# A change to a kernel

A Trainium2 kernel in raw Bass. Each change is traced through the code before it is run; then its result is given, and at the end why.

## The inputs

From the reference program:

~~~python
kernel_name = 'mk_conv_attn_hybrid_d4_conv_nchw128_5daa79'
~~~

The reference program's inputs, by name, type and shape:

~~~text
x: float32 [4, 128, 48, 48]
L0_conv_ln1_g: float32 [128]
L0_conv_ln1_b: float32 [128]
L0_conv_in_proj_w: float32 [512, 128]
L0_conv_conv_w: float32 [256, 1, 3, 3]
L0_conv_conv_b: float32 [256]
L0_conv_x_proj_w: float32 [4, 40, 256]
L0_conv_dt_w: float32 [4, 256, 8]
L0_conv_dt_b: float32 [4, 256]
L0_conv_A_logs: float32 [4, 256, 16]
L0_conv_Ds: float32 [4, 256]
L0_conv_outn_g: float32 [256]
L0_conv_outn_b: float32 [256]
L0_conv_out_proj_w: float32 [128, 256]
L1_conv_w_off: float32 [27, 128, 3, 3]
L1_conv_b_off: float32 [27]
L1_conv_weight: float32 [128, 128, 3, 3]
L1_conv_gamma: float32 [128]
L1_conv_beta: float32 [128]
L1_conv_run_mean: float32 [128]
L1_conv_run_var: float32 [128]
L2_attn_tok_W: float32 [128, 128]
L2_attn_tok_b: float32 [128]
L2_attn_ln1_g: float32 [8, 128]
L2_attn_ln1_b: float32 [8, 128]
L2_attn_Wq: float32 [8, 128, 128]
L2_attn_bq: float32 [8, 128]
L2_attn_Wk: float32 [8, 128, 128]
L2_attn_bk: float32 [8, 128]
L2_attn_Wv: float32 [8, 128, 128]
L2_attn_bv: float32 [8, 128]
L2_attn_Wo: float32 [8, 128, 128]
L2_attn_bo: float32 [8, 128]
L2_attn_ln2_g: float32 [8, 128]
L2_attn_ln2_b: float32 [8, 128]
L2_attn_W1: float32 [8, 128, 512]
L2_attn_b1: float32 [8, 512]
L2_attn_W2: float32 [8, 512, 128]
L2_attn_b2: float32 [8, 128]
L2_attn_proj: float32 [8, 44, 16]
L2_attn_enc_lin_W: float32 [128, 10]
L2_attn_enc_lin_b: float32 [10]
L2_attn_dec_lin_W: float32 [10, 128]
L2_attn_dec_lin_b: float32 [128]
L2_ffn_gate_w: float32 [64, 128]
L2_ffn_gate_b: float32 [64]
L2_ffn_weight1: float32 [64, 129, 512]
L2_ffn_weight2: float32 [64, 513, 128]
L3_attn_qkv_w: float32 [384, 128]
L3_attn_qkv_b: float32 [384]
L3_attn_out_w: float32 [128, 128]
L3_attn_out_b: float32 [128]
L3_ffn_gate_w: float32 [64, 128]
L3_ffn_gate_b: float32 [64]
L3_ffn_weight1: float32 [64, 129, 512]
L3_ffn_weight2: float32 [64, 513, 128]
~~~

## The kernel

This version passes the check below. Parts that the changes do not touch are left out, as marked.

~~~python
import numpy as np
import concourse.bass as bass
from concourse import mybir
from contextlib import ExitStack
F32 = mybir.dt.float32
BF16 = mybir.dt.bfloat16
I32 = mybir.dt.int32
U32 = mybir.dt.uint32
ALU = mybir.AluOpType
ACT = mybir.ActivationFunctionType
AX = mybir.AxisListType
TABLE = "natural_log_exp_and_others"
B, C, HH, WW = 4, 128, 48, 48
# ... lines 14 to 28 left out
    def put(self, kind, *key):
        self.total[kind] = self.total.get(kind, 0) + 1
        self.rank[kind, key] = self.total[kind]
        self.order.append((kind, key))
    def upto(self, kind, *key):
        return self.rank[kind, key]
# ... lines 35 to 39 left out
    def __init__(self, ph, cost, hop=.2):
        self.ph, self.cost, self.hop = ph, cost, hop
# ... lines 42 to 44 left out
        return (kind, key) in self.ready
    def put(self, kind, *key, us=None):
        self.ph.put(kind, *key)
        engine, usual = self.cost[kind]
        self.free[engine] = max(self.now[0], self.free[engine]) + (usual if us is None else us)
        self.now[0] = self.ready[kind, key] = self.free[engine] + self.hop
# ... lines 51 to 82 left out
def layer0(nc, A, X, K):
    ph = Phase(nc, "a")
    S, upto = ph.sem, ph.upto
    N, CS, BP = 16, 480, 256
# ... lines 87 to 92 left out
    col = ph.sb("col", [128, 2 + 2 * (1 + 9 + 4 + 2)])
# ... lines 94 to 100 left out
    sel = ph.sb("sel", [96, 32], BF16)
# ... lines 102 to 139 left out
    NU, UB = len(units), 20
    G = NU * N
# ... lines 142 to 160 left out
    def edge(t, g, other=False):
# ... lines 162 to 165 left out
    banks, freed, bank = [((), k) for k in range(8)], {}, {}
    crowded = [False]
# ... lines 168 to 170 left out
        crowded[0] = True
    def take(kind, *key):
        while not banks or crowded[0]:
            yield
        crowded[0] = True
        freed[kind, key], bank[kind, key] = banks.pop(0)
        ph.put(kind, *key)
    def give(taker, *signals):
        banks.append((signals, bank[taker]))
    def one_by_one(*jobs):
        for job in jobs:
            yield from job
# ... lines 183 to 224 left out
    def norm(b, c, halves=one_by_one):
# ... lines 226 to 230 left out
        give(("f_var", (b, c)), ("f_ln", 5 * b + c + 1))
# ... lines 232 to 234 left out
        give(("f_centre", (b, c)), ("f_norm", 5 * b + c + 1))
        yield
        yield from halves(front_in(b, 0, c), front_in(b, 1, c))
    def gate(b, c, halves=one_by_one):
        yield from halves(front_z(b, 0, c), front_z(b, 1, c))
        ph.put("z_store", b, c)
    def convs(b, c, halves=one_by_one):
        yield from halves(conv(b, 0, c), conv(b, 1, c))
    def front(b, first=0):
        for c in range(first, 5):
            yield from norm(b, c)
            yield from gate(b, c)
            if c > first:
# ... lines 248 to 254 stand in the diff
            yield from take("b_centre", k)
            yield
            yield from take("b_var", k)
            yield
            ph.put("b_rstd", k)
            give(("b_var", (k,)), ("b_ln", k + 1))
            yield
            yield
            ph.put("b_norm", k)
            give(("b_centre", (k,)), ("b_norm", k + 1))
            yield
            yield from take("b_out", k)
            yield
            ph.put("b_res", k)
            give(("b_out", (k,)), ("b_res", k + 1))
            yield
    def proj(u):
# ... lines 272 to 282 left out
        give(("px", (u,)), ("px_low", u + 1))
        yield
        for h in range(2):
            k = 2 * u + h
            yield from take("dt", u, h)
            crowded[0] = False
# ... lines 289 to 292 left out
            yield
            yield
# ... lines 295 to 300 stand in the diff
        if k // 9 < B - 1:
            return UB * (k // 9 + 1) - 1
        return NU - 1 - piece_of(k) * BP // CS
# ... lines 304 to 309 stand in the diff
        yield from convs(0, 0, both)
        yield from proj(0)
# ... lines 312 to 333 left out
    drain(first_maps())
# ... lines 335 to 345 left out
    for g in range(G):
# ... lines 347 to 365 left out
        if (g + AHEAD) % 2:
            p = (g + AHEAD) // 2 + NB
            if p < G // 2:
                while ("b_store", (2 * p // N,)) not in ph.rank:
                    crowded[0] = False
# ... lines 371 to 373 left out
        crowded[0] = n in (8, 10)
        next(nxt, None)
        while n == N - AHEAD - 1 and next(nxt, "end") != "end":
            crowded[0] = False
            further()
        for k in range(6 if u == 0 and not ready_for(1) else 4 if not ready_for(4) else 2 if u < 4 or UB <= u and u % UB < 5 and n % 2 else 1):
            crowded[0] = crowded[0] and ready_for(1) and k != (1 if ready_for(4) else 2)
            further()
    ph.put("c_spread", G - 1)
    ph.put("add", G - 2)
    ph.put("hc", G - 1)
    ph.put("add", G - 1)
    ph.put("y_out", NU - 1)
# ... lines 387 to 392 stand in the diff
        return places[bank[kind, key]]
    def silu_bank(what, key):
# ... lines 395 to 399 left out
    def piece(c):
        return slice(piece_of(c) * BP, piece_of(c) * BP + BP)
    def wait_lent(eng, place):
        for name, value in lent[place]:
            eng.wait_ge(S(name), value)
    with nc.Block() as block:
        @block.sync
        def _(sy):
            for dst, src in ((w_is[:, :], A["a_in"]), (col[:, :], A["a_col"]), (sel0[:, :], A["sel0"]),
                             (al[:, :, :, :], A["a_al"]), (w_x[:, :, :, :], A["a_x"]), (w_dt[:, :, :], A["a_dt"]),
                             (w_ob[:, :, :], A["a_o"])):
                sy.dma_start(dst, src).then_inc(S("load"), 16)
            for b in range(1, B):
                sy.dma_start(X[:, b * L:(b + 1) * L], A["x"][b]).then_inc(S("rest"), 16)
            for kind, key in ph.order:
# ... lines 415 to 419 left out
                elif kind == "b_centre":
# ... lines 421 to 424 left out
                    if k:
                        sy.wait_ge(S("b_out"), k)
                        sy.wait_ge(S("b_gate"), k)
                    sy.dma_start(szi, sz_dram[b, :, :, piece(k)]).then_inc(S("szi"), 16)
# ... lines 429 to 443 left out
        def _(pe):
# ... lines 445 to 450 left out
            pe.wait_ge(S("load"), 112)
# ... lines 452 to 455 left out
            for kind, key in ph.order:
# ... lines 457 to 459 left out
                if kind == "f_centre":
# ... lines 461 to 463 left out
                    mm(wait_bank(kind, key)[:, 0:CHUNK[c][1]], K["cj128"], xs(b, c)).then_inc(S(kind), 1)
                elif kind == "f_var":
# ... lines 466 to 468 left out
                    mm(p[:, 0:CHUNK[c][1]], K["j128"], sqf[:, 0:CHUNK[c][1]]).then_inc(S(kind), 1)
# ... lines 470 to 478 left out
                elif kind == "conv":
# ... lines 480 to 486 left out
                    for t in range(t0, min(t0 + 2, 9)):
                        dy, dx = t // 3, t % 3
# ... lines 489 to 500 left out
                elif kind == "b_var":
# ... lines 502 to 505 left out
                    mm(p[:, 0:BP], K["j256"], sq[:, 1, :], False, True).then_inc(S(kind), 1)
# ... lines 507 to 546 left out
                elif kind == "c_spread":
# ... lines 548 to 551 left out
                    if g:
                        pe.wait_ge(S("hc"), g)
# ... lines 554 to 557 left out
                elif kind == "add":
# ... lines 559 to 565 left out
                    pe.wait_ge(S("hc"), g + 1)
# ... lines 567 to 581 left out
        def _(v):
            steps = 0
            def chained(ins):
                nonlocal steps
                steps += 1
                ins.then_inc(S("chain"), 1)
                v.wait_ge(S("chain"), steps)
            v.memset(fb[96:105, :], 1.0).then_inc(S("padded"), 1)
            v.memset(less1[:, :], -1.0).then_inc(S("padded"), 1)
            v.wait_ge(S("load"), 112)
            v.tensor_copy(sel[:, :], sel0[:, 0:32]).then_inc(S("made"), 1)
            v.tensor_copy(nsel[:, :], sel0[0:64, 32:128]).then_inc(S("made"), 1)
            v.wait_ge(S("in_bias"), 1)
            v.tensor_scalar(w_is[:, :], w_is[:, :], lng, None, ALU.mult).then_inc(S("made"), 1)
            v.tensor_scalar(cj256[:, :], ident, -1.0 / 256, None, ALU.add).then_inc(S("made"), 1)
            v.tensor_scalar(nj256[:, :], K["j256"], -1.0, None, ALU.mult).then_inc(S("made"), 1)
            for h in range(2):
                v.tensor_scalar(w_og[:, h, :], w_ob[:, h, :], og[:, h, :], None, ALU.mult).then_inc(S("made"), 1)
                v.wait_ge(S("made"), 6 + 13 * h)
                v.tensor_scalar(w_ob[:, h, :], w_ob[:, h, :], ob[:, h, :], None, ALU.mult).then_inc(S("made"), 1)
                v.tensor_scalar(nbias[:, h:h + 1], convb[:, h, :], -1.0, None, ALU.mult).then_inc(S("made"), 1)
                for t in range(9):
                    v.tensor_scalar(cdiag[:, h, t, :], ident, convw[:, h, t:t + 1], None, ALU.mult).then_inc(S("made"), 1)
                chained(v.tensor_reduce(dsum[:, h:h + 1], Ds[:, h, :], AX.X, ALU.add))
                v.tensor_scalar(ddiag[:, h, :], ident, dsum[:, h:h + 1], None, ALU.mult).then_inc(S("made"), 1)
            chained(v.tensor_copy(bin_[:, :], pC[:, 1:8:2]))
            v.tensor_scalar(nbias[:, 2:4], bin_[:, 2:4], -1.0, None, ALU.mult).then_inc(S("made"), 1)
            v.wait_ge(S("a_exp"), 1)
            v.tensor_scalar(al[:, :, :, :], al[:, :, :, :], -1.0, None, ALU.mult).then_inc(S("made"), 1)
            v.wait_ge(S("made"), 5 + 2 * 13 + 2)
            v.wait_ge(S("padded"), 3)
            v.sem_inc(S("prepared"), 1)
            for kind, key in ph.order:
# ... lines 615 to 628 left out
                elif kind == "b_norm":
                    k = key[0]
                    v.wait_ge(S("b_rstd"), k + 1)
                    if k:
                        v.wait_ge(S("b_out"), k)
                    if k % 9 == 0:
                        v.wait_ge(S("z_stored"), 80 * min(k // 9 + 2, B))
                    v.tensor_tensor(t1, taken("b_centre", key).rearrange("p (j c) -> p j c", j=2),
                                    rs[:, 0:BP].unsqueeze(1).broadcast_to([128, 2, BP]), ALU.mult).then_inc(S(kind), 1)
                elif kind == "b_res":
                    k = key[0]
                    x = X[:, k // 9 * L:(k // 9 + 1) * L][:, piece(k)]
                    v.wait_ge(S("b_out"), k + 1)
                    v.tensor_tensor(x, x, taken("b_out", key)[:, 0:BP], ALU.add).then_inc(S(kind), 1)
# ... lines 643 to 651 left out
                elif kind == "hc":
# ... lines 653 to 656 left out
                    v.wait_ge(S("scan"), g + 1)
                    v.tensor_tensor(inner(H[:, g % NH, :], g), inner(H[:, g % NH, :], g),
                                    pC[:, 0:z].unsqueeze(1).broadcast_to([128, 2, z]), ALU.mult).then_inc(S(kind), 1)
            v.wait_ge(S("b_res"), 9 * B)
        @block.scalar
        def _(s):
            s.preload_act_table_set(TABLE)
            s.wait_ge(S("load"), 112)
            s.activation(al[:, :, :, :], al[:, :, :, :], ACT.Exp).then_inc(S("a_exp"), 1)
            prepared = False
            for kind, key in ph.order:
# ... lines 668 to 675 left out
                elif kind == "f_rstd":
# ... lines 677 to 681 left out
                    if b >= 2 and c == 0:
                        s.wait_ge(S("b_norm"), 9 * (b - 1))
                    s.activation(rs[:, 0:z], taken("f_var", key)[:, 0:z], ACT.Ln, bias=K["eps5"]).then_inc(S("f_ln"), 1)
                    s.wait_ge(S("f_ln"), k + 1)
                    s.activation(rs[:, 0:z], rs[:, 0:z], ACT.Exp, scale=-0.5).then_inc(S(kind), 1)
                elif kind == "in_out":
# ... lines 688 to 693 left out
                    s.activation(xpad[:, h, 1 + r0:1 + r0 + nr, 1:49], flat(taken("in", key)[:, 0:z]), ACT.Identity,
                                 bias=bin_[:, h:h + 1]).then_inc(S(kind), 1)
                elif kind == "si_exp":
# ... lines 697 to 703 left out
                    else:
# ... lines 705 to 707 left out
                        if b >= 2 and c == 0:
                            s.wait_ge(S("b_out"), 9 * (b - 1))
                    s.activation(silu_buf(what, b, h, c), silu_bank(what, (b, h, c))[:, 0:z], ACT.Exp,
                                 bias=nbias[:, h:h + 1] if what == "conv" else nbias[:, 2 + h:3 + h],
# ... lines 712 to 718 left out
                elif kind == "b_centre":
                    k = key[0]
                    s.wait_ge(S("b_centre"), k + 1)
                    s.activation(sq[:, :, :], taken(kind, key).rearrange("p (j c) -> p j c", j=2),
                                 ACT.Square).then_inc(S("b_square"), 1)
                elif kind == "b_rstd":
                    k = key[0]
                    s.wait_ge(S("b_var"), k + 1)
                    if k:
                        s.wait_ge(S("b_norm"), k)
                    if k % 9 == 0:
                        s.wait_ge(S("z"), 10 * min(k // 9 + 2, B))
                    s.activation(rs[:, 0:BP], taken("b_var", key)[:, 0:BP], ACT.Ln, bias=K["eps5"]).then_inc(S("b_ln"), 1)
                    s.wait_ge(S("b_ln"), k + 1)
# ... lines 733 to 763 left out
                elif kind == "sp_exp":
# ... lines 765 to 771 left out
                    s.activation(sp[:, 1, 0:z], sp[:, 0, 0:z], ACT.Identity, bias=K["one"]).then_inc(S("sp_more"), 1)
                elif kind == "sp_ln":
# ... lines 774 to 776 left out
                    s.activation(sp[:, 1, 0:z], sp[:, 1, 0:z], ACT.Identity, bias=less1[:, :]).then_inc(S("sp_round"), 1)
# ... lines 778 to 780 left out
                    s.activation(delta[:, u % 2, h, 0:z], sp[:, 0, 0:z], ACT.Ln, bias=K["one"]).then_inc(S(kind), 1)
# ... lines 782 to 787 left out
                elif kind == "dbu":
                    g = key[0]
                    u, n = divmod(g, N)
                    if g >= ND:
                        s.wait_ge(S("scan"), g - ND + 1)
# ... lines 793 to 798 left out
                elif kind == "exp":
# ... lines 800 to 805 left out
                    for h in ((0, 1), (1, 0))[g % 2]:
                        k = g % 2 + h
                        if k == 1 and g:
                            s.wait_ge(S("scan"), g)
                        elif g >= 2:
                            s.wait_ge(S("scan"), g - 1)
                        else:
                            wait_lent(s, 2 + k)
                        if g % (5 * N) < 2 and not (d and h):
                            at = 511 if d else 0 if h else 511 - CS
                            s.activation(pA[:, k, at:at + 1], K["one"], ACT.Copy, scale=0.0).then_inc(S("parted"), 1)
# ... lines 817 to 819 left out
                elif kind == "carry":
                    g = key[0]
                    u, n = divmod(g, N)
                    s.wait_ge(S("scan"), g + 1)
                    if g >= N:
                        s.wait_ge(S("joined"), g + 1)
                    s.activation(carry[:, :, n], edge(H[:, g % NH, :], g, True), ACT.Copy).then_inc(S(kind), 1)
                elif kind == "y_out":
# ... lines 828 to 831 left out
                    if b and u % UB < 5:
                        s.wait_ge(S("b_centre"), 9 * (b - 1) + -(-(at + z) // BP))
# ... lines 834 to 836 left out
        def _(g):
            g.memset(xpad[:, :, :, :], 0.0).then_inc(S("padded"), 1)
            for kind, key in ph.order:
# ... lines 840 to 843 left out
                elif kind == "b_norm":
                    k = key[0]
                    g.wait_ge(S("b_norm"), k + 1)
                    g.wait_ge(S("szi"), 16 * (k + 1))
                    g.tensor_tensor(t1, t1, szi, ALU.mult).then_inc(S("b_gate"), 1)
                elif kind == "sp_ln":
# ... lines 850 to 852 left out
                    g.tensor_tensor(sp[:, 1, 0:z], sp[:, 0, 0:z], sp[:, 1, 0:z], ALU.subtract).then_inc(S("sp_rest"), 1)
# ... lines 854 to 866 left out
                elif kind == "dbu":
# ... lines 868 to 870 left out
                    if i >= ND:
                        g.wait_ge(S("scan"), i - ND + 1)
# ... lines 873 to 879 left out
def layer1(nc, A, X, K):
    ph = Phase(nc, "b")
    S, upto = ph.sem, ph.upto
    NT, NG = L // 128, 5
    ident = K["ident"]
    tab = [nc.dram_tensor(f"b_tab{b}", (49 * 49, 512), F32, kind="Internal").ap() for b in range(B)]
    tv = [t.rearrange("(y x) (q c) -> y x q c", y=49, q=4) for t in tab]
    w_off = ph.sb("w_off", [128, 9, 32])
    w_c = ph.sb("w_c", [128, 9, 128])
    col = ph.sb("col", [128, 4])
    boff = ph.sb("boff", [128, 1])
    base = ph.sb("base", [128, 2, NT * 9])
    zero = ph.sb("zero", [49, 256])
    xpad = ph.sb("xpad", [128, 50, 50])
    TT = ph.sb("TT", [48, 48, 128])
# ... lines 895 to 901 left out
    bn = ph.sb("bn", [128, 3])
# ... lines 903 to 912 left out
        return x[:, c * 27:(c + k) * 27].rearrange("p (k t n) -> p k t n", k=k, t=3)
    def pieces(b):
# ... lines 915 to 921 stand in the diff
        ahead = pieces(b + 1) if b + 1 < B else []
        for j in range(NT):
            ph.put("sample", b, j)
            for piece in ahead[j:12:12] + ahead[12 + j:13 + j]:
                ph.put(*piece)
# ... lines 927 to 932 left out
    place = {piece: u % 2 for u, piece in enumerate(ring)}
    def wait_ring(eng, kind, key):
        u = ring.index((kind, key))
# ... lines 936 to 964 stand in the diff
                    n = b * NT + j
                    for t in range(9):
# ... lines 967 to 969 left out
                            out=gath[:, n % NG, t, :], out_offset=None, in_=tab[b],
                            in_offset=bass.IndirectOffsetOnAxis(ap=idx[:, b % 2, j * 9 + t:j * 9 + t + 1], axis=0)
# ... lines 972 to 978 stand in the diff
                    wait_ring(pe, kind, key)
                    for r in range(4):
                        c0 = b * L + (r4 * 4 + r) * 48
                        m = pe.transpose(pS[0:48, place[kind, key], r * 128:(r + 1) * 128], X[:, c0:c0 + 48], ident)
                    m.then_inc(S("rows"), 1)
                elif kind == "offset":
# ... lines 985 to 990 stand in the diff
                            pe.wait_ge(S("mask_exp"), 2 * b)
                    if u and t_end == 2:
                        pe.wait_ge(S("offset_out"), u)
                    for t in range(t_end - 2, t_end + 1):
                        dy, dx = t // 3, t % 3
                        for k in range(4 if r == 0 else 2):
                            y = 8 * (4 * r + k) + dy
                            m = pe.matmul(pF[32 * k:32 * k + 32, 0:CH].rearrange("p (a b) -> p a b", b=48), w_off[:, t, :],
                                          xpad[:, y:y + 8, dx:dx + 48], start=t == 0, stop=t == 8, skip_group_check=True)
# ... lines 1000 to 1034 left out
        def _(v):
            steps = 0
            def chained(ins):
                nonlocal steps
                steps += 1
                ins.then_inc(S("chain"), 1)
                v.wait_ge(S("chain"), steps)
# ... lines 1042 to 1052 stand in the diff
                    bb = b % 2
                    w = [wt[:, n, :] for n in range(10)]
                    if part == 0:
                        v.wait_ge(S("offset_turned"), b + 1)
                        for a in range(2):
                            for p, c, k in turned:
                                chained(v.tensor_tensor(tiled(w[a], c, k), tiled(base[:, a, :], c, k),
                                                        p[:, :, :, 9 * a:9 * a + 9], ALU.add))
                        v.sem_inc(S("places"), 1)
                    if part == 3:
                        v.wait_ge(S("mask_exp"), 2 * b + 2)
                        chained(v.tensor_scalar(w[9], w[9], 1.0, None, ALU.add))
                        chained(v.reciprocal(w[9], w[9]))
                    for a in {1: (0,), 2: (1,)}.get(part, ()):
                        p, f, c_, hi, lo = w[a], w[2 + a], w[4], w[5 + a], w[7 + a]
                        chained(v.tensor_scalar(p, p, -3.0, 51.0, ALU.max, ALU.min))
                        chained(v.tensor_copy(ti[:, :], p))
                        chained(v.tensor_copy(f, ti[:, :]))
                        chained(v.tensor_tensor(c_, f, p, ALU.is_gt))
                        chained(v.tensor_tensor(f, f, c_, ALU.subtract))
                        chained(v.tensor_tensor(p, p, f, ALU.subtract))
                        chained(v.tensor_scalar(hi, f, -1.0, None, ALU.is_ge))
                        chained(v.scalar_tensor_tensor(out=hi, in0=f, scalar=47.0, in1=hi, op0=ALU.is_le, op1=ALU.mult))
                        chained(v.tensor_scalar(f, f, -1.0, 47.0, ALU.max, ALU.min))
                        chained(v.tensor_tensor(lo, hi, p, ALU.mult))
                        chained(v.tensor_tensor(hi, hi, lo, ALU.subtract))
                    if part < 3:
                        continue
                    chained(v.tensor_tensor(w[6], w[6], w[9], ALU.mult))
                    chained(v.tensor_tensor(w[8], w[8], w[9], ALU.mult))
                    for q in range(4):
                        chained(v.tensor_tensor(wq[:, bb, :, q], w[5 + 2 * (q // 2)], w[6 + 2 * (q % 2)], ALU.mult))
                    chained(v.tensor_scalar(w[4], w[2], 49.0, 50.0, ALU.mult, ALU.add))
                    if b >= 2:
# ... lines 1087 to 1092 stand in the diff
                    g = gath[:, n % NG, :, :]
                    def weigh(k, q2, out):
# ... lines 1095 to 1110 left out
        @block.scalar
        def _(s):
# ... lines 1113 to 1121 stand in the diff
                    u = 12 * b + r4
                    s.wait_ge(S("rows"), u + 1)
                    if b and r4 == 0:
# ... lines 1125 to 1130 stand in the diff
                        s.wait_ge(S("offset"), 2 * b)
                    else:
# ... lines 1133 to 1135 left out
                elif kind == "offset" and key[2] == 8:
                    b, r, _ = key
                    z = 128 if r == 0 else 64
# ... lines 1139 to 1150 stand in the diff
                    s.wait_ge(S("index"), b + 1)
                    if n:
# ... lines 1153 to 1164 left out
                elif kind == "conv":
# ... lines 1166 to 1169 left out
                    if n == 0:
                        s.wait_ge(S("bn"), 1)
                    s.activation(X[:, c0:c0 + 128], pO[:, 0:128], ACT.Relu, scale=bn[:, 0:1],
                                 bias=bn[:, 2:3]).then_inc(S("conv_out"), 1)
            s.wait_ge(S("conv_out"), B * NT)
    ph.close()
def layer2a(nc, A, X, K):
    ph = Phase(nc, "c")
    S, upto = ph.sem, ph.upto
    EPS, STEPS, WC = 1e-4, 8 * B, 1624
# ... lines 1180 to 1184 left out
    pick = ph.sb("pick", [128, 88], BF16)
# ... lines 1186 to 1194 left out
    be = ph.sb("be", [128, 2, 9])
# ... lines 1196 to 1199 left out
    G = ph.sb("G", [128, 2, 4, CH])
# ... lines 1201 to 1223 left out
    mask, sel, less = (kon[:, k, :] for k in range(3))
# ... lines 1225 to 1237 left out
    def bias(n, j):
# ... lines 1239 to 1259 left out
    rank, banks, kept, freed, bank, jobs = [0], [(0.0, j, ()) for j in range(8)], [False, False], {}, {}, []
    def emitted(kind, *key):
        return (kind, key) in ready
    def put(kind, *key):
        ph.put(kind, *key)
        engine, us = COST[kind]
        free[engine] = max(now[0], free[engine]) + us
        now[0] = ready[kind, key] = free[engine] + HOP
# ... lines 1268 to 1296 left out
    def take(kind, *key, need=1, exp=False):
        while True:
            usable = [x for x in banks if not kept[x[1] // 4]]
            first = min(usable, default=None, key=lambda x: (x[0] > now[0], x[0] if x[0] > now[0] else sum(y[1] // 4 == x[1] // 4 for y in banks), x[0]))
            if len(usable) < need or exp and feeding[0]:
                yield
            elif max(first[0], fed[0] if exp else 0.0) > now[0]:
                now[0] = max(first[0], fed[0] if exp else 0.0)
                yield
            else:
                break
        banks.remove(first)
        _, bank[kind, key], freed[kind, key] = first
        inside[0] += exp
        put(kind, *key)
    def give(taker, kind, *key, signal=None):
        banks.append((ready[kind, key], bank[taker], ((signal or kind, upto(kind, *key)),)))
# ... lines 1314 to 1337 left out
    last, before = {}, {}
# ... lines 1339 to 1350 left out
        before[what, n, c] = last.get(slot)
# ... lines 1352 to 1580 left out
    def feed():
        waiting = []
        for n in range(STEPS + 1):
            for a in (0, 2, 4):
                part = [(n, a), (n, a + 1)] if n < STEPS else []
                if not part and not waiting:
# ... lines 1587 to 1600 left out
                waiting = [(m, c) for m, c in part if m // B == 3]
# ... lines 1602 to 1664 left out
        return max(upto(kind, n, c) for c in range(6))
    def wait_x(eng, n, c):
        if n < B:
            eng.wait_ge(S("tok_x"), upto("tok_x", n, c))
        elif n // B == 4:
            eng.wait_ge(S("dec_x"), upto("dec_x", n - B, c))
        else:
            eng.wait_ge(S("ffn_x"), upto("ffn_x", n - B, c))
    def wait_weights(eng, i):
        eng.wait_ge(S(f"weights{i % 2}"), 16 * (i // 2 + 1))
    with nc.Block() as block:
# ... lines 1676 to 1681 stand in the diff
            sy.dma_start(W[:, 1, :], A["c_W"][1]).then_inc(S("weights1"), 16)
            for i in range(2, 8):
# ... lines 1684 to 1694 left out
        def _(pe):
# ... lines 1696 to 1700 left out
                return at(kind, key)
            def wait_four(kind, key):
# ... lines 1703 to 1709 stand in the diff
                    p = wait_bank(kind, key)
                    wait_weights(pe, i)
# ... lines 1712 to 1743 left out
                elif kind == "cen":
                    what, n, c = key
                    p = wait_bank(kind, key)
                    mm(p[:, 0:CH], K["cj128"], xs(n, c)).then_inc(S(kind), 1)
                elif kind == "var":
                    p = wait_bank(kind, key)
                    pe.wait_ge(S("sq"), upto("sq", *key))
                    mm(p[:, 0:CH], K["j128"] if key[0] == "t" else mean0, ln_buffers(*key)[0]).then_inc(S(kind), 1)
# ... lines 1752 to 1774 left out
                elif kind == "kf":
                    n, c = key
                    wait_four(kind, key)
                    if n == 0:
                        pe.wait_ge(S("later"), 32)
# ... lines 1780 to 1833 left out
                elif kind == "qd":
                    n, c = key
                    wait_four(kind, key)
                    if n == 0:
                        pe.wait_ge(S("later"), 32)
# ... lines 1839 to 1852 left out
                elif kind == "qft":
                    n, c = key
                    wait_four(kind, key)
                    if n == 0:
                        pe.wait_ge(S("later"), 32)
                    p = half(kind, n, c)
                    rows = [slice(32 * i, 32 * i + 32) for i in range(4)]
                    for i, r in enumerate(rows):
                        mm(p[0:88, i, 0:CH], wsl(n, 1536, 88)[r, :], Q[r, n % 2, cs(c)], True, False)
# ... lines 1862 to 1867 stand in the diff
                    m.then_inc(S(kind), 1)
                elif kind in ("den", "num"):
# ... lines 1870 to 1905 left out
                elif kind == "dec":
# ... lines 1907 to 1909 left out
                    mm(p[:, 0:CH], decw[:, :], G[0:10, c % 2, 0, :]).then_inc(S(kind), 1)
# ... lines 1911 to 1916 left out
        def _(v):
            v.memset(ones[:, :], 1.0).then_inc(S("made"), 1)
            v.memset(nones[:, :], -1.0).then_inc(S("made"), 1)
            v.memset(Mz[:, :, :, :], 0.0).then_inc(S("made"), 1)
# ... lines 1921 to 1929 stand in the diff
                    i = key[0]
                    v.wait_ge(S("p_mm"), i + 1)
# ... lines 1932 to 2029 left out
                elif kind == "ctx_mask":
                    n = key[0]
                    if n == 0:
                        v.wait_ge(S("later"), 32)
# ... lines 2034 to 2041 left out
                    v.tensor_reduce(bs[:, n % 2, :], cT[:, :, :], AX.X, ALU.add).then_inc(S("ctx_sum"), 1)
                    v.wait_ge(S("ctx_sum"), n + 1)
# ... lines 2044 to 2049 stand in the diff
                    n, c = key
                    k = upto(kind, n, c)
                    most = mr[:, c % 2, :, :].rearrange("p i (t h) -> p t i h", h=2)
                    high, mid, low = (split(c, part) for part in range(3))
# ... lines 2054 to 2058 left out
                    v.tensor_tensor(mid, most, high, ALU.subtract).then_inc(S("q_rest"), 1)
                    v.tensor_tensor(most, most, high, ALU.subtract).then_inc(S("q_rest"), 1)
                    v.wait_ge(S("q_rest"), 2 * k)
                    v.tensor_tensor(low, most, mid, ALU.subtract).then_inc(S(kind), 1)
# ... lines 2063 to 2077 left out
                elif kind == "ffn_x":
                    n, c = key
                    v.wait_ge(S("down"), upto("down", n, c))
                    v.scalar_tensor_tensor(out=xs(n, c), in0=at("down", key)[:, 0:CH], scalar=bias(n, 8), in1=xs(n, c),
# ... lines 2082 to 2090 left out
        def _(s):
            s.dma_start(hm[:, :, :], A["c_hm"]).then_inc(S("load"), 16)
# ... lines 2093 to 2101 stand in the diff
                    if what == "t":
                        s.wait_ge(S("cen"), upto("cen", *key))
# ... lines 2104 to 2116 left out
                elif kind == "rs":
                    buf = ln_buffers(*key)[0]
                    s.wait_ge(S("var"), upto("var", *key))
                    s.activation(buf, at("var", key)[:, 0:CH], ACT.Ln, bias=K["eps5"]).then_inc(S("ln"), 1)
# ... lines 2121 to 2145 left out
                elif kind == "k_exp":
# ... lines 2147 to 2152 left out
                    s.activation(kf, kf, ACT.Exp, bias=npk[:, h:h + 1]).then_inc(S(kind), 1)
# ... lines 2154 to 2173 left out
                elif kind == "inv":
# ... lines 2175 to 2181 left out
                    s.activation(buf, at("den", key)[:, 0:CH], ACT.Ln, bias=bs[:, n % 2, 1:2]).then_inc(S("inv_ln"), 1)
# ... lines 2183 to 2195 left out
                elif kind == "latent":
# ... lines 2197 to 2199 left out
                    s.activation(G[0:10, c % 2, 0, :], at("enc", key)[0:10, 0:CH], ACT.Gelu,
                                 bias=misc[0:10, 150:151]).then_inc(S(kind), 1)
                elif kind == "dec":
                    n, c = key
                    s.wait_ge(S("dec"), upto("dec", n, c))
                    s.activation(xs(n, c), at("dec", key)[:, 0:CH], ACT.Identity, bias=tokw[:, 139:140]).then_inc(S("dec_x"), 1)
# ... lines 2206 to 2212 left out
        def _(g):
            for kind, key in ph.order:
# ... lines 2215 to 2235 left out
                elif kind == "kf_less":
# ... lines 2237 to 2239 left out
                    g.tensor_tensor(KF[:, c, :, :, :], KF[:, c, :, :, :],
                                    dg[:, c % 2, :].rearrange("p (i g) -> p i g", i=4).unsqueeze(3).broadcast_to([128, 4, 6, 44]),
                                    ALU.subtract).then_inc(S(kind), 1)
# ... lines 2243 to 2264 left out
def experts(nc, A, X, K, name):
    ph = Phase(nc, name)
    S = ph.sem
    E, GE, NB = 64, 4, 4
# ... lines 2269 to 2336 left out
    with nc.Block() as block:
# ... lines 2338 to 2348 left out
        def _(pe):
            def mm(out, lhsT, rhs, start=True, stop=True):
                return pe.matmul(out, lhsT, rhs, start=start, stop=stop, skip_group_check=True)
            for kind, key in ph.order:
                if kind == "centre":
# ... lines 2354 to 2356 left out
                    mm(bank[2 * (q % 4)][:, 0:CH], K["cj128"], xs(*chunks[q])).then_inc(S("centre"), 1)
                elif kind == "var":
# ... lines 2359 to 2364 left out
                    mm(bank[2 * (q % 4) + 1][:, 0:CH], K["j128"], sqr[q % 4]).then_inc(S("var"), 1)
                elif kind == "gate":
                    q = key[0]
                    n, b2 = q % 4, chunks[q][0] % 2
                    if q == 0:
                        pe.wait_ge(S("load"), 80)
# ... lines 2371 to 2453 left out
        def _(v):
            v.memset(H[:, :, :, :, :], 0.0).then_inc(S("h_zero"), 1)
            for kind, key in ph.order:
# ... lines 2457 to 2485 left out
                elif kind == "keep":
# ... lines 2487 to 2491 left out
                    v.reciprocal(st[:, pr, 10:11], st[:, pr, 9:10]).then_inc(S("inv_sum"), 1)
                    v.wait_ge(S("inv_sum"), pr + 1)
                    if pr == 0:
                        v.wait_ge(S("load"), 80)
# ... lines 2496 to 2539 left out
        def _(s):
            s.dma_start(gw[:, :], A[f"{name}_g"]).then_inc(S("load"), 16)
            s.dma_start(b1r[:, :], w1d[:, 128, :]).then_inc(S("load"), 16)
            for b2 in range(2):
                s.dma_start(b2e[64 * b2:64 * b2 + 64, :], w2d[:, 512, :]).then_inc(S("load"), 16)
            s.dma_start(rows[:, :, :], A["rows"]).then_inc(S("load"), 16)
            s.preload_act_table_set(TABLE)
            for kind, key in ph.order:
                if kind == "centre":
                    q = key[0]
                    n = q % 4
                    s.wait_ge(S("centre"), q + 1)
# ... lines 2552 to 2554 left out
                elif kind == "var":
                    q = key[0]
                    n = q % 4
                    s.wait_ge(S("var"), q + 1)
                    s.activation(sqr[n], bank[2 * n + 1][:, 0:CH], ACT.Ln, bias=K["eps5"]).then_inc(S("ln"), 1)
                    s.wait_ge(S("ln"), q + 1)
                    s.activation(sqr[n], sqr[n], ACT.Exp, scale=-0.5).then_inc(S("rstd"), 1)
                elif kind == "gate":
# ... lines 2563 to 2565 left out
                    if q == 0:
                        s.wait_ge(S("load"), 80)
                    s.wait_ge(S("logit"), q + 1)
                    s.activation(LG[64 * b2:64 * b2 + 64, pr, c * CH:(c + 1) * CH],
                                 bank[2 * (q % 4)][64 * b2:64 * b2 + 64, 0:CH], ACT.Identity,
                                 bias=gw[64 * b2:64 * b2 + 64, E:E + 1]).then_inc(S("logit_out"), 1)
# ... lines 2572 to 2599 left out
def attention(nc, A, X, K):
    ph = Phase(nc, "e")
    S, upto = ph.sem, ph.upto
    SCALE = float(1.0 / np.sqrt(32))
    NT, QB, NP, NR, SLACK, EARLY = L // 128, 512, 12, 4, 2, 1024
# ... lines 2605 to 2610 left out
    bias = ph.sb("bias", [128, 1])
# ... lines 2612 to 2614 left out
    Kt = ph.sb("K", [128, 2, L])
# ... lines 2616 to 2618 left out
    part = ph.sb("part", [128, NR, 4, 4, 5])
# ... lines 2620 to 2632 left out
    def first(j, t):
# ... lines 2634 to 2642 left out
    now, put, aside, until, spawn = line.now, line.put, line.aside, line.until, line.spawn
    pairs, freed, place, wanted = [(0.0, k, ()) for k in range(3)], {}, {}, [0]
    def take(kind, *key, us=None):
        while True:
            first = min(pairs, default=None, key=lambda x: x[0])
            if len(pairs) <= wanted[0]:
                yield
            elif first[0] > now[0]:
                now[0] = first[0]
                yield
            else:
                break
        pairs.remove(first)
        _, place[kind, key], freed[kind, key] = first
        put(kind, *key, us=us)
    def give(taker, *pieces):
        pairs.append((max(line.ready[piece] for piece in pieces), place[taker],
                      tuple((kind, upto(kind, *key)) for kind, key in pieces)))
# ... lines 2661 to 2835 left out
        for k, piece in enumerate(ahead):
# ... lines 2837 to 2866 left out
    with nc.Block() as block:
        @block.tensor
        def _(pe):
# ... lines 2870 to 2875 left out
            pe.wait_ge(S("load"), 32)
            pe.wait_ge(S("ones"), 4)
            mm(pO[:, 0:2], w[:, 384:512], w[:, 514:516]).then_inc(S("bias_mm"), 1)
            for kind, key in ph.order:
                if kind == "ln":
                    b, g = key
                    sl = wait_slot(kind, key)
                    mm(sl[:, 0, 0:width(g)], K["cj128"], X[:, group(b, g)]).then_inc(S("ln"), 1)
                elif kind == "var":
# ... lines 2885 to 2887 left out
                    mm(slot[place["ln", key]][:, 1, 0:width(g)], K["j128"], sqr[:, k % 2, 0:width(g)]
                       ).then_inc(S("var"), 1)
# ... lines 2890 to 2991 left out
            v.tensor_tensor(bias[:, :], pO[:, 1:2], w[:, 514:515], ALU.add).then_inc(S("bias"), 1)
# ... lines 2993 to 3057 left out
        def _(s):
# ... lines 3059 to 3062 left out
            for kind, key in ph.order:
# ... lines 3064 to 3071 left out
                elif kind == "rstd":
# ... lines 3073 to 3075 left out
                    s.activation(r, slot[place["ln", key]][:, 1, 0:width(g)], ACT.Ln,
                                 bias=K["eps5"]).then_inc(S("ln_v"), 1)
# ... lines 3078 to 3148 left out
def program(nc, A, out, only="abcdef"):
    with ExitStack() as held:
        Xt = held.enter_context(nc.sbuf_tensor("X", [128, T], F32))
        cst = held.enter_context(nc.sbuf_tensor("cst", [128, 5, 128], F32))
        X = Xt[:, :]
        K = {"ident": cst[:, 0, :], "j128": cst[:, 1, :], "j256": cst[:, 2, :], "cj128": cst[:, 4, :],
# ... lines 3155 to 3180 left out
def layout(i):
# ... lines 3182 to 3198 left out
    sel = (np.arange(96)[:, None] % 32 == np.arange(32)[None]).astype(f)
# ... lines 3200 to 3230 left out
    pick = (row % 2 == np.arange(88)[None] // 44).astype(f) * (row < 6)
# ... lines 3232 to 3274 left out
~~~

## The check

Each version is built for the chip and then run in the instruction-level simulator with its race detector on. The run must end, and the outputs must be finite and agree with the reference within bounds. A version can fail by a data race, a semaphore race, a deadlock, NaN or inf, wrong values, a read of memory that it has not written, or a refusal by the build. The simulator fills memory that was never written with NaN and refuses most reads of bytes that still belong to an earlier tile.

## Change 1, to the kernel above

~~~diff
--- before.py
+++ after.py
@@ -248,7 +248,7 @@
                 yield from convs(b, c - 1)
         yield from convs(b, 4)
     def back(b):
-        for c in range(9):
+        for c in range(9 if b < B - 1 else 6):
             k = 9 * b + c
             while ("y_out", (y_last(k),)) not in ph.rank:
                 yield
@@ -295,6 +295,26 @@
             ph.put("sp_max", u, h)
             give(("dt", (u, h)), ("sp_max", k + 1))
             ph.put("du", u, h)
+    def centre(k):
+        yield from take("b_centre", k)
+    def var(k):
+        yield from take("b_var", k)
+        ph.put("b_rstd", k)
+        give(("b_var", (k,)), ("b_ln", k + 1))
+    def norm_out(k):
+        ph.put("b_norm", k)
+        give(("b_centre", (k,)), ("b_norm", k + 1))
+        yield from ()
+    def project(k):
+        yield from take("b_out", k)
+    def add_in(k):
+        ph.put("b_res", k)
+        give(("b_out", (k,)), ("b_res", k + 1))
+        yield from ()
+    def last_pieces(k):
+        yield from one_by_one(centre(k), var(k), centre(k + 1), norm_out(k), var(k + 1), project(k), centre(k + 2),
+                              norm_out(k + 1), add_in(k), var(k + 2), project(k + 1), norm_out(k + 2), add_in(k + 1),
+                              project(k + 2), add_in(k + 2))
     def piece_of(k):
         return k % 9 if k // 9 < B - 1 else 8 - k % 9
     def y_last(k):
@@ -304,6 +324,9 @@
     def drain(target):
         for _ in target:
             crowded[0] = False
+    def free_of_crowd(target):
+        crowded[0] = False
+        yield from target
     def first_maps():
         yield from norm(0, 0, both)
         yield from both(norm(0, 1, both), gate(0, 0, both))
@@ -387,6 +410,8 @@
     while todo:
         crowded[0] = False
         further()
+    banks.extend([((("hc", G),), 5)] + [((("scan", G),), k) for k in (2, 3, 4)])
+    drain(free_of_crowd(last_pieces(9 * B - 3)))
     conv_ends = [key[:3] for kind, key in ph.order if kind == "conv" and key[3] == 8]
     conv_no = {key: k for k, key in enumerate(conv_ends)}
     def taken(kind, key):
@@ -915,7 +940,7 @@
         return ([("rows", b, r4) for r4 in range(12)] + [("pad", b)] + [("offset", b, r, t) for r in range(2) for t in (2, 5, 8)] +
                 [("weights", b, part) for part in range(4)])
     first = pieces(0)
-    for piece in [first[12]] + first[0:6] + first[13:16] + first[6:12] + first[16:]:
+    for piece in first[0:2] + [first[12]] + first[2:6] + first[13:19] + first[6:12] + first[19:]:
         ph.put(*piece)
     ph.put("weigh", 0, 0)
     for b in range(B):
@@ -936,29 +961,35 @@
         if u >= 2:
             before, its = ring[u - 2]
             eng.wait_ge(S(before + "_out"), upto(before, *its))
+    def store_rows(eng, b, y, dy, dx):
+        eng.dma_start(tv[b][1 - dy + y.start:1 - dy + y.stop, 1 - dx:49 - dx, 2 * dy + dx, :]
+                      .rearrange("y x c -> x y c"), TT[:, y, :]).then_inc(S("table"), 16)
     def wait_gathered(eng, n, k):
         eng.wait_ge(S(f"gather{n % NG}_{k}"), 16 * 3 * (n // NG + 1))
     with nc.Block() as block:
         @block.sync
         def _(sy):
             sy.wait_ge(S("zero"), 1)
-            for b in range(B):
-                sy.dma_start(tv[b][0, :, 0:2, :].rearrange("x q c -> x (q c)"), zero[:, :]).then_inc(S("edge"), 16)
-                sy.dma_start(tv[b][48, :, 2:4, :].rearrange("x q c -> x (q c)"), zero[:, :]).then_inc(S("edge"), 16)
+            def edges(b):
+                sy.dma_start(tv[b][0, :, 0:2, :].rearrange("x q c -> x (q c)"), zero[:, :]).then_inc(S(f"edge{b}"), 16)
+                sy.dma_start(tv[b][48, :, 2:4, :].rearrange("x q c -> x (q c)"), zero[:, :]).then_inc(S(f"edge{b}"), 16)
                 for dst in (tv[b][1:49, 0, 0, :], tv[b][0:48, 0, 2, :], tv[b][1:49, 48, 1, :], tv[b][0:48, 48, 3, :]):
-                    sy.dma_start(dst, zero[0:48, 0:128]).then_inc(S("edge"), 16)
+                    sy.dma_start(dst, zero[0:48, 0:128]).then_inc(S(f"edge{b}"), 16)
+            edges(0)
             for b in range(B):
                 for part in range(2):
                     y = slice(24 * part, 24 * part + 24)
                     sy.wait_ge(S("rows_out"), 12 * b + 6 * part + 6)
-                    for dy in range(2):
+                    for dy in range(2 if b or not part else 1):
                         for dx in range(2):
-                            sy.dma_start(tv[b][1 - dy + y.start:1 - dy + y.stop, 1 - dx:49 - dx, 2 * dy + dx, :]
-                                         .rearrange("y x c -> x y c"), TT[:, y, :]).then_inc(S("table"), 16)
+                            store_rows(sy, b, y, dy, dx)
+                if b == 0:
+                    for later in range(1, B):
+                        edges(later)
         @block.gpsimd
         def _(g):
-            g.wait_ge(S("edge"), 16 * 6 * B)
             for b in range(B):
+                g.wait_ge(S(f"edge{b}"), 16 * 6)
                 g.wait_ge(S("index"), b + 1)
                 g.wait_ge(S("table"), 128 * (b + 1))
                 for j in range(NT):
@@ -972,7 +1003,6 @@
                         ).then_inc(S(f"gather{n % NG}_{t // 3}"), 16)
         @block.tensor
         def _(pe):
-            pe.wait_ge(S("load"), 80)
             for kind, key in ph.order:
                 if kind == "rows":
                     b, r4 = key
@@ -985,6 +1015,7 @@
                     b, r, t_end = key
                     u = 2 * b + r
                     if r == 0 and t_end == 2:
+                        pe.wait_ge(S("load"), 80)
                         pe.wait_ge(S("padded"), b + 1)
                         if b:
                             pe.wait_ge(S("places"), b)
@@ -1042,11 +1073,6 @@
             v.memset(zero[:, :], 0.0).then_inc(S("zero"), 1)
             v.memset(xpad[:, :, :], 0.0).then_inc(S("pad_zero"), 1)
             v.wait_ge(S("load"), 80)
-            v.wait_ge(S("bn_root"), 1)
-            chained(v.reciprocal(bn[:, 0:1], bn[:, 0:1]))
-            chained(v.tensor_tensor(bn[:, 0:1], bn[:, 0:1], col[:, 0:1], ALU.mult))
-            chained(v.tensor_tensor(bn[:, 1:2], bn[:, 0:1], col[:, 2:3], ALU.mult))
-            v.tensor_tensor(bn[:, 2:3], col[:, 1:2], bn[:, 1:2], ALU.subtract).then_inc(S("bn"), 1)
             for kind, key in ph.order:
                 if kind == "weights":
                     b, part = key
@@ -1087,6 +1113,12 @@
                         for k in range(3):
                             wait_gathered(v, (b - 1) * NT - 1, k)
                     v.tensor_tensor(idx[:, bb, :], w[4], w[3], ALU.add).then_inc(S("index"), 1)
+                    if b == 0:
+                        v.wait_ge(S("bn_root"), 1)
+                        chained(v.reciprocal(bn[:, 0:1], bn[:, 0:1]))
+                        chained(v.tensor_tensor(bn[:, 0:1], bn[:, 0:1], col[:, 0:1], ALU.mult))
+                        chained(v.tensor_tensor(bn[:, 1:2], bn[:, 0:1], col[:, 2:3], ALU.mult))
+                        v.tensor_tensor(bn[:, 2:3], col[:, 1:2], bn[:, 1:2], ALU.subtract).then_inc(S("bn"), 1)
                 elif kind == "sample":
                     b, j = key
                     n = b * NT + j
@@ -1113,9 +1145,6 @@
             for dst, src in ((w_off[:, :, :], A["b_off"]), (w_c[:, :, :], A["b_w"]), (col[:, :], A["b_col"]),
                              (boff[:, :], A["b_boff"]), (base[:, :, :], A["b_base"])):
                 s.dma_start(dst, src).then_inc(S("load"), 16)
-            s.wait_ge(S("load"), 80)
-            s.activation(bn[:, 0:1], col[:, 3:4], ACT.Sqrt, bias=K["eps5"]).then_inc(S("bn_root"), 1)
-            s.preload_act_table_set(TABLE)
             for kind, key in ph.order:
                 if kind == "rows":
                     b, r4 = key
@@ -1125,6 +1154,10 @@
                         s.wait_ge(S("table"), 128 * b)
                     s.activation(TT[:, r4 * 4:r4 * 4 + 4, :], pS[0:48, place[kind, key], :].rearrange("p (r c) -> p r c", r=4),
                                  ACT.Copy).then_inc(S("rows_out"), 1)
+                    if u == 11:
+                        s.wait_ge(S("rows_out"), 12)
+                        for dx in range(2):
+                            store_rows(s, 0, slice(24, 48), 1, dx)
                 elif kind == "pad":
                     b = key[0]
                     if b:
@@ -1139,12 +1172,17 @@
                     s.wait_ge(S("offset"), 2 * b + r + 1)
                     if b and r == 0:
                         s.wait_ge(S("offset_turned"), b)
+                    if b == 0 and r == 0:
+                        s.wait_ge(S("load"), 80)
                     s.activation(off[0:z, r, :], pF[0:z, 0:CH], ACT.Identity, bias=boff[0:z, :]).then_inc(S("offset_out"), 1)
                 elif kind == "weights" and key[1] == 0:
                     b = key[0]
                     s.wait_ge(S("places"), b + 1)
                     for p, c, k in turned:
                         s.activation(tiled(wt[:, 9, :], c, k), p[:, :, :, 18:27], ACT.Exp, scale=-1.0).then_inc(S("mask_exp"), 1)
+                    if b == 0:
+                        s.activation(bn[:, 0:1], col[:, 3:4], ACT.Sqrt, bias=K["eps5"]).then_inc(S("bn_root"), 1)
+                        s.preload_act_table_set(TABLE)
                 elif kind == "weigh":
                     b, j = key
                     n = b * NT + j
@@ -1676,6 +1714,7 @@
         @block.sync
         def _(sy):
             sy.dma_start(W[:, 0, :], A["c_W"][0]).then_inc(S("weights0"), 16)
+            sy.wait_ge(S("load"), 32)
             sy.dma_start(pos[:, 0:L], A["c_pe"]).then_inc(S("pos"), 16)
             for b in range(B):
                 sy.dma_start(scr[b], X[:, b * L:(b + 1) * L]).then_inc(S(f"saved{b}"), 16)
@@ -1703,7 +1742,7 @@
                 for name, value in freed[kind, key]:
                     pe.wait_ge(S(name), value)
             pe.wait_ge(S("load"), 32)
-            pe.wait_ge(S("made"), 7)
+            pe.wait_ge(S("made"), 6)
             for kind, key in ph.order:
                 if kind == "p_mm":
                     i = key[0]
@@ -1862,6 +1901,8 @@
                     pe.wait_ge(S("q2"), upto("q2", n, c))
                     for i, r in enumerate(rows):
                         mm(p[0:88, i, 0:CH], less[r, :], qsq[r, c % 2, :], False, False)
+                    if n == 0:
+                        pe.wait_ge(S("pick_made"), 1)
                     pe.wait_ge(S("mt_out"), upto("mt_out", n, c))
                     for i, r in enumerate(rows):
                         m = mm(p[0:88, i, 0:CH], pick[r, :], Mt[r, c % 2, :], False, True)
@@ -1921,9 +1962,7 @@
             v.memset(eps[:, 0, :], EPS).then_inc(S("made"), 1)
             v.memset(eps[:, 1, :], 18 * EPS).then_inc(S("made"), 1)
             v.tensor_copy(identh[:, :], ident).then_inc(S("made"), 1)
-            v.wait_ge(S("later"), 32)
-            v.tensor_copy(pick[:, :], sel).then_inc(S("made"), 1)
-            v.wait_ge(S("made"), 7)
+            v.wait_ge(S("made"), 6)
             v.wait_ge(S("load"), 32)
             for kind, key in ph.order:
                 if kind == "p_be":
@@ -2044,6 +2083,9 @@
                     v.tensor_scalar(bs[:, n % 2, :], bs[:, n % 2, :], EPS, None, ALU.mult).then_inc(S("ctx_eps"), 1)
                 elif kind == "q_max":
                     n, c = key
+                    if n == 0 and upto(kind, n, c) == 1:
+                        v.wait_ge(S("later"), 32)
+                        v.tensor_copy(pick[:, :], sel).then_inc(S("pick_made"), 1)
                     v.wait_ge(S("qd"), upto("qd", n, c))
                     v.tensor_reduce(mr[:, c % 2, :, :], heads("qd", n, c), AX.X, ALU.max).then_inc(S(kind), 1)
                 elif kind == "q_split":
@@ -2093,9 +2135,8 @@
             s.dma_start(misc[:, :], A["c_misc"]).then_inc(S("load"), 16)
             s.dma_start(d2[:, :], A["c_d2"]).then_inc(S("later"), 16)
             s.dma_start(kon[:, :, :], A["c_kon"]).then_inc(S("later"), 16)
+            s.wait_ge(S("load"), 32)
             s.dma_start(sincos[:, :, :], A["c_sc"]).then_inc(S("sincos"), 16)
-            s.preload_act_table_set(TABLE)
-            s.wait_ge(S("load"), 32)
             for kind, key in ph.order:
                 if kind == "sq":
                     what, n, c = key
~~~

### Trace

1. The diff in order.
 - layer0 `back`: the last batch stops after 6 pieces.
 - layer0 `last_pieces`: k=33..35 are emitted as a software pipeline after the main loop, and PSUM banks 5, 2, 3, 4 join `banks`. Buffers: `t1`, `rs`, `sq`, `szi`. Semaphores: `b_*`, `szi`, `hc`, `scan`.
 - layer1 piece order for batch 0: two rows, pad, four rows, six offsets, six rows, weights.
 - layer1 `edge` becomes `edge0..3`; edges of batches 1..3 are issued after batch 0's stores.
 - layer1 `table`: two of batch 0's eight stores move to the Activation queue.
 - layer1: the PE `load` wait moves to offsets, the `bn` chain moves behind the first `index`, and Sqrt plus the table preload move behind the first mask exp.
 - layer2a: sync and scalar wait `load` before `pos` and `sincos`; a preload goes; `made` 7 becomes 6; `pick` is made at the first `q_max` with a new `pick_made`.

2. Bank lending. Does anything still use banks 2..5 at that point? `exp` uses `k = g % 2 + h`, so k is 0, 1 or 2, with `wait_lent(s, 2 + k)`: `pA` is banks 2, 3, 4. Reuse of `pA` in the passing lines waits only on `scan`, and `carry` waits `scan` at g+1, so the count is one per g and `scan` G is the last reader. `pC` is read by `hc`, counted per g (`pe.wait_ge(S("hc"), g)`), so G is its last. That bank 5 is `pC` is in a left-out line; its signal matches. The initial list has `range(8)`, so `places` serves these numbers.

3. Emission loop. `take` spins on `not banks or crowded[0]`. `free_of_crowd` clears the flag before the first take, and `drain` clears it after every yield. Four banks are added, and each `give` returns one, so the pool does not run dry: at worst two centres, one var and one out are held together.

4. Order produced: centre33, var33, rstd33, centre34, norm33, var34, rstd34, out33, centre35, norm34, res33, var35, rstd35, out34, norm35, res34, out35, res35. Can a single buffer be overwritten early?
 - `sq`: scalar squares 34 only after rstd33, which waits `b_var` 34, so PE has read `sq` of 33. Rstd34 likewise precedes square 35.
 - `rs`: rstd34 waits `b_norm` 34 and rstd35 waits 35, so the previous norm has read it.
 - `t1`: norm34 waits `b_out` 34, meaning out33 has read it; norm35 waits 35.
 - `szi`: the load for 34 waits `b_out` 34 and `b_gate` 34, after the gate of 33 read it.
 Each centre bank is returned only after its norm.

5. Is there a cycle? Sync's centre34 waits for out33, which is listed later. Sync has nothing else out33 needs: szi33 was issued at centre33, which waits only for out32. PE reaches out33 after var34; var34 needs square34, which follows rstd33. Gate33 needs norm33 and szi33. Gate34 needs szi34, issued after out33, and norm34, whose rstd34 needs var34 and norm33. Out34 then proceeds; centre35 and var35 precede it and need only rstd34. Norm35 needs out34, gate35 needs szi35, out35 ends. No cycle. Bank signals point at earlier listed events.

6. Are the y inputs ready? Pieces 2, 1, 0 give `y_last` of NU-2, NU-1, NU-1; both `y_out` entries are put before. The final `v.wait_ge(S("b_res"), 9 * B)` still counts 36.

7. layer1 order. Indices: rows 0..11, pad 12, offsets 13..18, weights 19..22. The new list covers each once. PE: rows 0 and 1, rows 2..5 through the ring, then offset r=0, which waits `load` 80 and `padded` 1. Scalar: rows 0 and 1 out, pad, rows 2..5 out, offset r=0. Offset r=1 at t_end 2 waits `offset_out` 1, given by scalar's r=0 output. No circle. Rows transposes read `X` and `ident`, neither loaded by this phase's `load`. The first `w_off` read is behind the moved wait, and `boff` behind scalar's new one. Could the turned banks be hit by rows 6..11 now? Their allocation is left out; in later batches ring transposes already follow the turning, with `places` and `mask_exp` waited for at offsets and not before the ring transposes, so nothing printed shows a shared ring bank.

8. `table`. Batch 0: sync part 0 gives 4 stores, part 1 gives 2, scalar 2, so 8 x 16 = 128. Could a batch 1 store fill in for a late scalar store? Batch 1's first store waits `rows_out` 18; scalar's batch 1 row 0 waits `table` 128 before writing `TT`, so `rows_out` stays at 12 until all eight land. That wait also protects `TT` against both queues. Scalar's own stores wait `rows_out` 12; as the Trainium skill on DMA says, only the full increment means the data landed, and the consumer waits for the full 128. Row span for dy=1 is 24..48, in range.

9. Edges. Each `edge{b}` receives 2+4=6 DMAs, 96, and gpsimd waits 96 before batch b's gathers. Edge cells and stores are disjoint: for q=0, edges take row 0 and column 0, stores take rows and columns 1..48. `zero` is waited once by sync and never rewritten in printed lines.

10. `bn`. Scalar's Sqrt writes `bn[:, 0:1]` with `col` loaded. Vector waits `bn_root` after `index` of batch 0; scalar reaches Sqrt after `places` 1, emitted in part 0, earlier in vector order. Chained steps keep counting. Scalar's conv waits `bn` 1. The Exp before Sqrt finds layer0's TABLE set, and TABLE is preloaded again after Sqrt. The Trainium skill on ScalarE warns that a missing function gives wrong values silently, and that the back end normally places a load; layer2a therefore begins with TABLE as well.

11. layer2a. `made`: ones, nones, Mz, eps twice, identh make 6, agreeing with both new waits. Any wait for 7 in left-out lines cannot be seen. `later` readers printed: `kf`, `qd`, `qft` and `ctx_mask` each wait 32 at n=0. `pick` is written by vector before the first `q_max`, after `later` 32; PE waits `pick_made` 1 at n=0 before reading it. Does this need the first `q_max` to have n=0? Steps are fed from n=0 upward. Could PE block vector? The copy precedes the `qd` wait and needs only a DMA. `load` has two DMAs, 32, both issued before scalar's wait, so the sync wait ends.

12. Weighing: every printed dependency closes. The riskiest new access is `b_norm` 34 writing `t1` in the overlapped tail, closed by `v.wait_ge(S("b_out"), k)`; next is the split `table` count, closed by scalar's wait at 128 before batch 1's rows. What remains is left-out lines such as another `made` wait. A pass is expected.

Verdict before the run: it passes the check (chance of passing: 83 in 100).

### Result

The version passed the check. It also gave the right result on a Trainium2 chip.

## Why change 1 passed

A near version failed with a semaphore race:

~~~text
SemaphoreRace: Pool (I-46934) waits for semaphore $104 b_edge >= 96, which can be met by SP (I-46868) (incremented it to 16), SP (I-46869) (incremented it to 32), SP (I-46870) (incremented it to 48), SP (I-46871) (incremented it to 64), SP (I-46872) (incremented it to 80), SP (I-46873) (incremented it to 96) and also by SP (I-46894) (incremented it to 304), SP (I-46895) (incremented it to 320), SP (I-46896) (incremented it to 336), SP (I-46897) (incremented it to 352), SP (I-46898) (incremented it to 368), SP (I-46899) (incremented it to 384): on hardware the wait may pass after either.
~~~

From that version to this one:

~~~diff
--- before.py
+++ after.py
@@ -972,8 +972,8 @@
             sy.wait_ge(S("zero"), 1)
             def edges(b):
-                sy.dma_start(tv[b][0, :, 0:2, :].rearrange("x q c -> x (q c)"), zero[:, :]).then_inc(S("edge"), 16)
-                sy.dma_start(tv[b][48, :, 2:4, :].rearrange("x q c -> x (q c)"), zero[:, :]).then_inc(S("edge"), 16)
+                sy.dma_start(tv[b][0, :, 0:2, :].rearrange("x q c -> x (q c)"), zero[:, :]).then_inc(S(f"edge{b}"), 16)
+                sy.dma_start(tv[b][48, :, 2:4, :].rearrange("x q c -> x (q c)"), zero[:, :]).then_inc(S(f"edge{b}"), 16)
                 for dst in (tv[b][1:49, 0, 0, :], tv[b][0:48, 0, 2, :], tv[b][1:49, 48, 1, :], tv[b][0:48, 48, 3, :]):
-                    sy.dma_start(dst, zero[0:48, 0:128]).then_inc(S("edge"), 16)
+                    sy.dma_start(dst, zero[0:48, 0:128]).then_inc(S(f"edge{b}"), 16)
             edges(0)
             for b in range(B):
@@ -990,5 +990,5 @@
         def _(g):
             for b in range(B):
-                g.wait_ge(S("edge"), 16 * 6 * (b + 1))
+                g.wait_ge(S(f"edge{b}"), 16 * 6)
                 g.wait_ge(S("index"), b + 1)
                 g.wait_ge(S("table"), 128 * (b + 1))
~~~

The place closest to breaking is layer1's edge zeroing. The change issues `edges(0)` first and the edges of batches 1 to 3 only after batch 0's stores, while gpsimd waits per batch instead of once for all 24 DMAs.

With one shared `edge`, batch 0's wait would be for 96 while up to 384 increments can be outstanding. The near version's message says so: Pool waits for `b_edge >= 96`, which the SP DMAs I-46868 to I-46873 (16 to 96) can meet, "and also" I-46894 to I-46899 (304 to 384). Nothing makes the later DMAs follow that wait or the increments that it counts. The DMA skill page gives the rule: engines of one DMA finish independently, so when two DMAs in flight share a semaphore, a later one's early increments can fill the count.

This version gives each batch its own `S(f"edge{b}")`. Six DMAs times 16 make exactly 96, and `g.wait_ge(S(f"edge{b}"), 16 * 6)` needs all of them. The old kernel's single wait, `16 * 6 * B`, was also the full total.

`table` is shared across batches, but scalar waits `128 * b` before a batch's first `rows_out`, so the next batch's stores cannot start early.

The trace in hindsight. The forecast was right. Step 9 closed the edge count, 6 DMAs and 96 per `edge{b}`, though it did not say that a shared semaphore would race; step 8 did the equivalent test for `table` in full. Step 12 named `t1` and `table` as riskiest, not the edges.

Step 3 is false: "at worst two centres, one var and one out are held together". In step 4's own order var34 is given back before out33 is taken, and centre34, out33 and centre35 are then held, so the worst is three banks at once, fewer than the four added. Step 5 says centre33 "waits only for out32"; the printed lines make sync wait for `b_gate` as well as `b_out`, and lines 421 to 424 of that branch are left out. The missing wait is for the gate of piece 32, so it adds no cycle.

Steps 2, 7 and 11 rest partly on left-out lines: that bank 5 is `pC`, where the turned banks lie, and other waits on `made`. The pass settles these for the checker, and the run on the chip gave the right result.

To carry over. When DMAs once covered by a single wait for their full total are split into groups waited on one after another, check that every later group's increments on the same semaphore are ordered after an earlier group's wait or after the increments that this wait counts.
